# A change to a kernel

A Trainium2 kernel in raw Bass for eight cores. Each change is traced through the code before it is run; then its result is given, and at the end why.

## The inputs

The reference program's inputs, by name, type and shape, before any split over the cores:

~~~text
x: float32 [16, 128, 256]
ctx_2048: float32 [16, 128, 256]
mask_BxS2_bk0: bool [16, 128]
L0_attn_ln_g: float32 [256]
L0_attn_ln_b: float32 [256]
L0_attn_Wq: float32 [256, 256]
L0_attn_bq: float32 [256]
L0_attn_Wk: float32 [256, 256]
L0_attn_bk: float32 [256]
L0_attn_Wv: float32 [256, 256]
L0_attn_bv: float32 [256]
L0_attn_Wo: float32 [256, 256]
L0_attn_bo: float32 [256]
L0_xattn_norm_w: float32 [256]
L0_xattn_wq: float32 [256, 256]
L0_xattn_wk: float32 [256, 256]
L0_xattn_wv: float32 [256, 256]
L0_xattn_wo: float32 [256, 256]
L0_xattn_wg: float32 [256, 256]
L0_ffn_gate_w: float32 [8, 256]
L0_ffn_wd: float32 [8, 64, 256]
L0_ffn_bd: float32 [8, 64]
L0_ffn_wu: float32 [8, 256, 64]
L0_ffn_bu: float32 [8, 256]
L0_ffn_ws_d: float32 [64, 256]
L0_ffn_bs_d: float32 [64]
L0_ffn_ws_u: float32 [256, 64]
L0_ffn_bs_u: float32 [256]
~~~

## The kernel

This version passes the check below. Parts that the changes do not touch are left out, as marked.

~~~python
import concourse.bass as bass
from concourse import mybir
from contextlib import ExitStack
F32 = mybir.dt.float32
BF16 = mybir.dt.bfloat16
U8 = mybir.dt.uint8
ALU = mybir.AluOpType
ACT = mybir.ActivationFunctionType
AX = mybir.AxisListType
CORES = 8
BATCH = 16
NB = BATCH // CORES
P = 128
D = 256
KC = D // P
NH = 16
DH = D // NH
NR = 4
NJ = 2
HJ = NH // NJ
HP = HJ // 2
NE = 8
BD = 64
EC = NE * BD // P
HALF = KC * P
SCALE = DH ** -0.5
BIG = -1.0e30
EPS_LN = 1e-5
EPS_RMS = 1e-6
EPS_R = EPS_LN * EPS_RMS / (1.0 + EPS_RMS)
def decoder_layer(nc, x, ctx_in, mask_rows_in, mask_cols_in, cols_in, rows_in, wa_in, wo_a_in, wb_in, wdn_in,
                  wup_in, wsu_in, bsd_in, out):
    es = ExitStack()
    with es:
        def sb(name, shape, dt=F32):
            return es.enter_context(nc.sbuf_tensor(name, shape, dt))
        def sem(name):
            return es.enter_context(nc.semaphore(name))
        def each(name, shape, dt=F32):
            return [sb(f"{name}{b}", shape, dt) for b in range(NB)]
        def sems(names):
            return [[sem(f"{n}{b}") for b in range(NB)] for n in names.split()]
        identf = sb("identf", [P, P])
        identb = sb("identb", [P, P], BF16)
        ones = sb("ones", [P, P])
        warm_bf = sb("warm_bf", [P, P], BF16)
        neg_half = sb("neg_half", [P, 2])
        causal = sb("causal", [P, P], BF16)
        later = sb("later", [P, P], BF16)
        drop = sb("drop", [P, P], BF16)
        head_of = sb("head_of", [P, HP])
        head_row = sb("head_row", [P, HP, P], BF16)
        parity = sb("parity", [P, 2])
        wa = sb("wa", [P, 3, KC, D])
        wo_a = sb("wo_a", [P, KC, D])
        wb = sb("wb", [P, 5, KC, D])
        wdn = sb("wdn", [P, KC, NE * BD + BD + NE])
        wup = sb("wup", [P, EC, D])
        wsu = sb("wsu", [P, D])
        vecs = sb("vecs", [P, 5 * KC + EC])
        g_col, b_col, nw_col = (vecs[:, i * KC:(i + 1) * KC] for i in range(3))
        bq_col, bk_col = (vecs[:, i * KC:(i + 1) * KC] for i in range(3, 5))
        bd_col = vecs[:, 5 * KC:]
        nw_rms = sb("nw_rms", [P, KC])
        bsd_col = sb("bsd_col", [BD, 1])
        row_bc = sb("row_bc", [P, 3, D])
        mask_u8 = sb("mask_u8", [P, NB, P], U8)
        maskc_u8 = sb("maskc_u8", [P, NB], U8)
        mask_f = sb("mask_f", [P, NB, P])
        mask_any = sb("mask_any", [P, NB])
        none_valid = sb("none_valid", [P, NB])
        valid = sb("valid", [P, NB])
        counted = sb("counted", [P, NB])
        key_bias = sb("key_bias", [P, NB])
        mask_bf = sb("mask_bf", [P, NB, P], BF16)
        x_in, xn, x_bo = (each(n, [P, D]) for n in ("x_in", "xn", "x_bo"))
        c_t = sb("c_t", [P, NB, KC, P])
        t1, t2, t3 = (each(n, [P, KC, P]) for n in ("t1_", "t2_", "t3_"))
        q_a, q_b = (each(n, [P, KC, 2, P]) for n in ("q_a", "q_b"))
        k_a, k_b = (each(n, [P, KC, P]) for n in ("k_a", "k_b"))
        v_a, v_b = (each(n, [P, NH // 2, 3, DH]) for n in ("v_a", "v_b"))
        den_a = sb("den_a", [P, 3, DH])
        den_b = each("den_b", [P, 3, DH])
        nm = each("nm", [P, NR, 32], BF16)
        nmt = each("nmt", [P, P], BF16)
        e = each("e", [P, NR, KC, 2, P])
        rec = each("rec", [P, HALF])
        o_t = each("o_t", [P, KC, P])
        y_b, z_b, gate, x1, xr, x2, x2_b, o_out = (each(n, [P, D]) for n in (
            "y_b", "z_b", "gate", "x1_", "xr", "x2_", "x2_b", "o_out"))
        parts = sb("parts", [P, 4, NB, 12])
        mv_x, mv_a, mv_r, mv_b, mv_c = (each(n, [P, 2]) for n in ("mv_x", "mv_a", "mv_r", "mv_b", "mv_c"))
        rs_x, rs_a, rs_r, rs_b, rs_c = (each(n, [P, 1]) for n in ("rs_x", "rs_a", "rs_r", "rs_b", "rs_c"))
        warm = sb("warm", [P, 1])
        lg, top8, is_above, is_second, count, taken, chosen, share, comb = (
            each(n, [P, NE]) for n in "lg top8 is_above is_second count taken chosen share comb".split())
        middle, above = (each(n, [P, 1]) for n in ("middle", "above"))
        h, hc = (each(n, [P, EC, P]) for n in ("h", "hc"))
        hs = each("hs", [P, P])
        S = es.enter_context(nc.psum_tensor("S", [P, NR, KC, 2, P], F32))
        GA, GB = ([es.enter_context(nc.psum_tensor(f"{n}{b}", [P, 512], F32)) for b in range(NB)] for n in ("GA", "GB"))
        (vec_ld, mask_ld, c_ld, wq_ld, wk_ld, wv_ld, woa_ld, rows_ld, wkv_ld, wqg_ld, wob_ld, wdn_ld, wup_ld,
         wsu_ld, bsd_ld) = (sem(n) for n in "vec_ld mask_ld c_ld wq_ld wk_ld wv_ld woa_ld rows_ld wkv_ld wqg_ld "
                            "wob_ld wdn_ld wup_ld wsu_ld bsd_ld".split())
        x_ld, = sems("x_ld")
        out_st = sem("out_st")
        (warm_ok, fill_ok, ident_ok, pattern_ok, head_ok, rows_ok, keys_ok) = (
            sem(n) for n in "warm_ok fill_ok ident_ok pattern_ok head_ok rows_ok keys_ok".split())
        (max_mm, nm_ok, mt_mm, mt_sb, s_mm, e_ok, sum_mm, att_mm, o_ok, wo_mm) = sems(
            "max_mm nm_ok mt_mm mt_sb s_mm e_ok sum_mm att_mm o_ok wo_mm")
        (vex_ok, rsx_ok, xn_ok, xbo_ok, t1_mm, t1_sb, qa_mm, qa_sb, ka_mm, ka_sb, va_mm, vr_sb, va_sb, em_ok, ver_ok,
         rsr_ok, vea_ok, rsa_ok, rec_ok, xr_ok, x1_ok) = sems(
             "vex_ok rsx_ok xn_ok xbo_ok t1_mm t1_sb qa_mm qa_sb ka_mm ka_sb va_mm vr_sb va_sb em_ok ver_ok "
             "rsr_ok vea_ok rsa_ok rec_ok xr_ok x1_ok")
        (kb_mm, kb_sb, vb_mm, vb_sb, den_ok, t2_mm, t2_sb, qb_mm, qb_sb, gate_mm, gate_ok, veb_ok, rsb_ok, x2_ok,
         x2b_ok) = sems("kb_mm kb_sb vb_mm vb_sb den_ok t2_mm t2_sb qb_mm qb_sb gate_mm gate_ok veb_ok rsb_ok x2_ok x2b_ok")
        (t3_mm, t3_sb, lg_mm, lg_sb, mid_ok, share_ok, h_mm, h_ok, hs_mm, hs_ok, comb_ok, ct_mm, ct_sb, ce_mm, hc_ok,
         up_mm, vec_ok, rsc_ok, out_ok) = sems(
             "t3_mm t3_sb lg_mm lg_sb mid_ok share_ok h_mm h_ok hs_mm hs_ok comb_ok ct_mm ct_sb ce_mm hc_ok "
             "up_mm vec_ok rsc_ok out_ok")
        def job(n, j):
            return n * NJ + j + 1
        def chunks(t):
            return t.rearrange("p (c t) -> p c t", c=KC)
        def bank(r):
            return S[:, r, :, :, :].rearrange("p c a k -> p (c a k)")
        def up_bank(b):
            return (GA[0], bank(3))[b][:, 0:D]
        def spread_bank(b):
            return (GB[0], bank(1))[b]
        def turned(b):
            return GB[b][:, 0:P // 2].bitcast(BF16)
        def flat(t):
            return t.rearrange("p c t -> p (c t)")
        def pairs(t):
            return t.rearrange("p (h a d) -> p h a d", a=2, d=DH)
        block = es.enter_context(nc.Block())
        @block.sync
        def _(sp):
            def load(dst, src, loaded):
                sp.dma_start(dst, src).then_inc(loaded, 16)
            load(x_in[0][:, :], x[0], x_ld[0])
            load(wa[:, 0], wa_in[:, 0], wq_ld)
            load(x_in[1][:, :], x[1], x_ld[1])
            load(wa[:, 1], wa_in[:, 1], wk_ld)
            load(wa[:, 2], wa_in[:, 2], wv_ld)
            load(c_t[:, :, :, :], ctx_in, c_ld)
            load(wb[:, 2:4], wb_in[:, 2:4], wkv_ld)
            load(mask_u8[:, :, :].rearrange("p b k -> p (b k)"), mask_rows_in.to_broadcast([P, NB * P]), mask_ld)
            load(maskc_u8[:, :], mask_cols_in, mask_ld)
            load(wo_a[:, :, :], wo_a_in, woa_ld)
            load(row_bc[:, :, :].rearrange("p a n -> p (a n)"), rows_in.to_broadcast([P, 3 * D]), rows_ld)
            load(wb[:, 0:2], wb_in[:, 0:2], wqg_ld)
            load(wb[:, 4], wb_in[:, 4], wob_ld)
            load(wdn[:, :, :], wdn_in, wdn_ld)
            load(bsd_col[:, :], bsd_in, bsd_ld)
            load(wup[:, :, :], wup_in, wup_ld)
            load(wsu[:, :], wsu_in, wsu_ld)
            for b in range(NB):
                sp.wait_ge(out_ok[b], 1)
                sp.dma_start(out[b], o_out[b][:, :]).then_inc(out_st, 16)
            sp.wait_ge(out_st, 16 * NB)
        @block.gpsimd
        def _(pool):
            gp = nc.gpsimd
            def rstd(b, mv, rs, ve_ok, rs_ok):
                pool.wait_ge(ve_ok[b], 1)
                gp.tensor_tensor(rs[b][:, :], mv[b][:, 1:2], neg_half[:, 0:1], ALU.pow).then_inc(rs_ok[b], 1)
            def residual_a(b):
                if b == 0:
                    pool.wait_ge(rows_ld, 16)
                pool.wait_ge(xn_ok[b], 1)
                gp.tensor_tensor(x_bo[b][:, :], x_in[b][:, :], row_bc[:, 0, :], ALU.add).then_inc(xbo_ok[b], 1)
            def residual_c(b):
                pool.wait_ge(x2_ok[b], 1)
                gp.tensor_tensor(x2_b[b][:, :], x2[b][:, :], row_bc[:, 1, :], ALU.add).then_inc(x2b_ok[b], 1)
            def counted_keys(b):
                if b == 0:
                    pool.wait_ge(keys_ok, 1)
                gp.tensor_tensor(den_b[b][:, 0::2, :], den_a[:, 0::2, :],
                                 counted[:, b:b + 1].unsqueeze(1).to_broadcast([P, 2, DH]), ALU.mult).then_inc(den_ok[b], 1)
            def value_bias(b):
                if b == 0:
                    pool.wait_ge(rows_ld, 16)
                pool.wait_ge(vr_sb[b], 1)
                gp.tensor_tensor(v_a[b][:, :, 0::2, :], v_a[b][:, :, 0::2, :], pairs(row_bc[:, 2, :]), ALU.add).then_inc(va_sb[b], 1)
            def drop_later_keys(b):
                pool.wait_ge(e_ok[b], job(0, 0))
                weights = e[b][:, 0:2, :, :, :].rearrange("p r c a q -> p (r c a) q")
                gp.affine_select(out=weights, in_=weights, compare_op=ALU.is_ge, fill=0.0, base=0, pattern=[[0, HJ], [1, P]],
                                 channel_multiplier=-1).then_inc(em_ok[b], 1)
            gp.memset(identf[:, :], 0.0)
            gp.memset(identb[:, :], 0.0).then_inc(ident_ok, 1)
            pool.wait_ge(ident_ok, 1)
            for ident in (identf, identb):
                last = gp.affine_select(out=ident[:, :], in_=ident[:, :], compare_op=ALU.not_equal, fill=1.0,
                                        base=0, pattern=[[-1, P]], channel_multiplier=1)
            last.then_inc(ident_ok, 1)
            gp.memset(causal[:, :], 0.0)
            gp.memset(later[:, :], 0.0).then_inc(pattern_ok, 1)
            for b in range(NB):
                gp.memset(v_a[b][:, :, 1, :], 0.0)
                gp.memset(v_b[b][:, :, 1, :], 0.0)
                gp.memset(den_b[b][:, 1, :], 0.0).then_inc(den_ok[b], 1)
            pool.wait_ge(pattern_ok, 1)
            gp.affine_select(out=causal[:, :], in_=causal[:, :], compare_op=ALU.is_ge, fill=BIG,
                             base=0, pattern=[[-1, P]], channel_multiplier=1)
            gp.affine_select(out=later[:, :], in_=later[:, :], compare_op=ALU.is_ge, fill=BIG,
                             base=0, pattern=[[1, P]], channel_multiplier=-1).then_inc(pattern_ok, 1)
            pool.wait_ge(fill_ok, 1)
            rstd(0, mv_x, rs_x, vex_ok, rsx_ok)
            rstd(1, mv_x, rs_x, vex_ok, rsx_ok)
# ... lines 213 to 219 left out
            rstd(0, mv_a, rs_a, vea_ok, rsa_ok)
            drop_later_keys(1)
            rstd(1, mv_r, rs_r, ver_ok, rsr_ok)
            rstd(1, mv_a, rs_a, vea_ok, rsa_ok)
            counted_keys(1)
            rstd(0, mv_b, rs_b, veb_ok, rsb_ok)
            residual_c(0)
            rstd(1, mv_b, rs_b, veb_ok, rsb_ok)
            residual_c(1)
            rstd(0, mv_c, rs_c, vec_ok, rsc_ok)
            rstd(1, mv_c, rs_c, vec_ok, rsc_ok)
        @block.scalar
        def _(act):
            ac = nc.scalar
            act.dma_start(vecs[:, :], cols_in).then_inc(vec_ld, 16)
            act.wait_ge(fill_ok, 1)
            ac.activation(warm[:, :], neg_half[:, 0:1], ACT.Exp)
            act.wait_ge(head_ok, 1)
            ac.activation(head_row[:, :, :], head_of[:, :].unsqueeze(2).to_broadcast([P, HP, P]), ACT.Copy).then_inc(rows_ok, 1)
            act.wait_ge(vec_ld, 16)
            def normed_a(b):
                act.wait_ge(t1_mm[b], 1)
                ac.activation(t1[b][:, 0, :], GA[b][:, 0:P], ACT.Identity, scale=g_col[:, 0:1],
                              bias=b_col[:, 0:1]).then_inc(t1_sb[b], 1)
            def keys_a(b):
                act.wait_ge(ka_mm[b], 1)
                for c in range(KC):
                    last = ac.activation(k_a[b][:, c, :], GA[b][:, c * P:(c + 1) * P], ACT.Identity, bias=bk_col[:, c:c + 1])
                last.then_inc(ka_sb[b], 1)
            def values_a(b):
                act.wait_ge(va_mm[b], 1)
                ac.activation(v_a[b][:, :, 0::2, :], pairs(GA[b][:, 0:D]), ACT.Copy).then_inc(vr_sb[b], 1)
            def values_b(b):
                if b == 0:
                    act.wait_ge(keys_ok, 1)
                act.wait_ge(vb_mm[b], 1)
                ac.activation(v_b[b][:, :, 0::2, :], pairs(GA[b][:, 0:D]), ACT.Copy,
                              scale=valid[:, b:b + 1]).then_inc(vb_sb[b], 1)
            def keys_b(b):
                act.wait_ge(kb_mm[b], 1)
                ac.activation(flat(k_b[b][:, :, :]), GA[b][:, 0:HALF], ACT.Copy).then_inc(kb_sb[b], 1)
            def turned_maxima(n, b):
                act.wait_ge(mt_mm[b], n + 1)
                ac.activation(nmt[b][:, :], turned(b), ACT.Copy).then_inc(mt_sb[b], 1)
            def weights(n, b, j):
                act.wait_ge(s_mm[b], n + 1)
                ac.activation(e[b][:, 2 * j:2 * j + 2, :, :, :].rearrange("p r c a q -> p (r c a q)"),
                              S[:, 2 * j:2 * j + 2, :, :, :].rearrange("p r c a q -> p (r c a q)"), ACT.Exp,
                              scale=SCALE, bias=(0.0, key_bias[:, b:b + 1])[n]).then_inc(e_ok[b], 1)
            def gate_b(b):
                act.wait_ge(gate_mm[b], 1)
                ac.activation(gate[b][:, :], GA[b][:, 0:D], ACT.Tanh, scale=0.5).then_inc(gate_ok[b], 1)
            def share_of_two(b):
                act.wait_ge(mid_ok[b], 1)
                ac.activation(share[b][:, :], lg[b][:, :], ACT.Tanh, bias=middle[b][:, :]).then_inc(share_ok[b], 1)
            def turned_weights(b):
                act.wait_ge(ct_mm[b], 1)
                ac.activation(hs[b][BD:BD + NE, :], bank(2)[0:NE, 0:P], ACT.Copy).then_inc(ct_sb[b], 1)
            def turned_x2():
                act.wait_ge(t3_mm[1], 1)
                ac.activation(t3[1][:, 0, :], GA[1][:, 0:P], ACT.Copy).then_inc(t3_sb[1], 1)
            def shared_inner(b):
                if b == 0:
                    act.wait_ge(bsd_ld, 16)
                act.wait_ge(hs_mm[b], 1)
                ac.activation(hs[b][0:BD, :], GB[b][0:BD, 0:P], ACT.Gelu, bias=bsd_col[:, :]).then_inc(hs_ok[b], 1)
            def inner(b):
                act.wait_ge(h_mm[b], 1)
                for j in range(EC):
                    last = ac.activation(h[b][:, j, :], GA[b][:, j * P:(j + 1) * P], ACT.Gelu, bias=bd_col[:, j:j + 1])
                last.then_inc(h_ok[b], 1)
            def last_weights():
                weights(1, 1, 1)
                ac.activation(warm[:, :], neg_half[:, 0:1], ACT.Gelu)
# ... lines 294 to 327 left out
        def _(dve):
            v = nc.vector
            def statistics(b, i, y):
                v.bn_stats(parts[:, i, b, 0:6], y)
                dve.drain()
            def gathered(b, i, mv, ve_ok):
                v.bn_aggr(mv[b][:, :], parts[:, i, b, 0:9 + 3 * (i == 1)]).then_inc(ve_ok[b], 1)
            def normed(dst, y, mv, rs):
                return v.tensor_scalar(dst, y, mv[:, 0:1], rs[:, 0:1], ALU.subtract, ALU.mult)
            def statistics_x(b):
                dve.wait_ge(x_ld[b], 16)
                statistics(b, 0, x_in[b][:, :])
                gathered(b, 0, mv_x, vex_ok)
            def norm_x(b):
                dve.wait_ge(rsx_ok[b], 1)
                normed(xn[b][:, :], x_in[b][:, :], mv_x[b], rs_x[b]).then_inc(xn_ok[b], 1)
            def normed_a(b):
                dve.wait_ge(t1_mm[b], 1)
                v.tensor_scalar(t1[b][:, 1, :], GB[b][:, 0:P], g_col[:, 1:2], b_col[:, 1:2], ALU.mult,
                                ALU.add).then_inc(t1_sb[b], 1)
            def queries_a(b):
                dve.wait_ge(qa_mm[b], 1)
                for c in range(KC):
                    last = v.scalar_tensor_tensor(out=q_a[b][:, c, :, :],
                                                  in0=GB[b][:, c * P:(c + 1) * P].unsqueeze(1).to_broadcast([P, 2, P]),
                                                  scalar=bq_col[:, c:c + 1], in1=parity[:, :].unsqueeze(2).to_broadcast([P, 2, P]),
                                                  op0=ALU.add, op1=ALU.mult)
                last.then_inc(qa_sb[b], 1)
            def normed_b(b):
                dve.wait_ge(t2_mm[b], 1)
                v.tensor_tensor(t2[b][:, :, :], chunks(GB[b][:, 0:HALF]), nw_rms[:, :].unsqueeze(2).to_broadcast([P, KC, P]),
                                ALU.mult).then_inc(t2_sb[b], 1)
            def queries_b(b):
                dve.wait_ge(qb_mm[b], 1)
                for a in range(2):
                    last = v.tensor_scalar(q_b[b][:, :, a, :], chunks(GB[b][:, 0:HALF]), parity[:, a:a + 1], None, ALU.mult)
                last.then_inc(qb_sb[b], 1)
            def maxima(n, b):
                dve.wait_ge(max_mm[b], n + 1)
                v.tensor_reduce(nm[b][:, :, 0:HP], S[:, :, :, :, :].rearrange("p r c a k -> p r (c a) k"),
                                op=ALU.max, axis=AX.X, negate=True).then_inc(nm_ok[b], 1)
            def attended(n, b):
                dve.wait_ge(sum_mm[b], n + 1)
                v.reciprocal(rec[b][:, :], GA[b][:, 0:HALF]).then_inc(rec_ok[b], 1)
                dve.drain()
                dve.wait_ge(att_mm[b], n + 1)
                v.tensor_tensor(flat(o_t[b][:, :, :]), GB[b][:, 0:HALF], rec[b][:, :], ALU.mult).then_inc(o_ok[b], 1)
            def statistics_a(b):
                dve.wait_ge(wo_mm[b], 1)
                statistics(b, 1, GA[b][:, 0:D])
                v.bn_aggr(mv_r[b][:, :], parts[:, 1, b, 0:9]).then_inc(ver_ok[b], 1)
                gathered(b, 1, mv_a, vea_ok)
            def norm_a(b):
                dve.wait_ge(rsr_ok[b], 1)
                normed(xr[b][:, :], GA[b][:, 0:D], mv_r[b], rs_r[b]).then_inc(xr_ok[b], 1)
                dve.wait_ge(rsa_ok[b], 1)
                normed(x1[b][:, :], GA[b][:, 0:D], mv_a[b], rs_a[b]).then_inc(x1_ok[b], 1)
            def add_b(b):
                dve.wait_ge(gate_ok[b], 1)
                dve.wait_ge(wo_mm[b], 2)
                v.scalar_tensor_tensor(out=z_b[b][:, :], in0=gate[b][:, :], scalar=1.0, in1=GB[b][:, 0:D],
                                       op0=ALU.add, op1=ALU.mult)
                dve.drain()
                v.scalar_tensor_tensor(out=y_b[b][:, :], in0=z_b[b][:, :], scalar=0.5, in1=x1[b][:, :],
                                       op0=ALU.mult, op1=ALU.add)
                dve.drain()
                statistics(b, 2, y_b[b][:, :])
                gathered(b, 2, mv_b, veb_ok)
            def norm_b(b):
                dve.wait_ge(rsb_ok[b], 1)
                normed(x2[b][:, :], y_b[b][:, :], mv_b[b], rs_b[b]).then_inc(x2_ok[b], 1)
            def turned_x2(b):
                dve.wait_ge(t3_mm[b], 1)
                if b == 0:
                    v.tensor_copy(t3[b][:, 0, :], GA[b][:, 0:P]).then_inc(t3_sb[b], 1)
                v.tensor_copy(t3[b][:, 1, :], GB[b][:, 0:P]).then_inc(t3_sb[b], 1)
            def router(b):
                dve.wait_ge(lg_mm[b], 1)
# ... lines 406 to 410 left out
                v.scalar_tensor_tensor(out=middle[b][:, :], in0=largest, scalar=second, in1=neg_half[:, 0:1],
                                       op0=ALU.add, op1=ALU.mult).then_inc(mid_ok[b], 1)
                v.tensor_scalar(is_second[b][:, :], lg[b][:, :], second, 0.5, ALU.is_equal, ALU.mult)
                v.tensor_scalar(above[b][:, :], largest, second, 0.5, ALU.is_gt, ALU.mult)
# ... lines 415 to 422 left out
            def router_weights(b):
                dve.drain()
                dve.wait_ge(share_ok[b], 1)
                v.scalar_tensor_tensor(out=comb[b][:, :], in0=share[b][:, :], scalar=1.0, in1=chosen[b][:, :],
                                       op0=ALU.add, op1=ALU.mult).then_inc(comb_ok[b], 1)
            def weighted(b):
                dve.wait_ge(h_ok[b], 1)
                dve.wait_ge(ce_mm[b], 1)
                for half in range(2):
                    v.tensor_tensor(flat(hc[b][:, 2 * half:2 * half + 2, :]), flat(h[b][:, 2 * half:2 * half + 2, :]),
                                    spread_bank(b)[:, 2 * half * P:(2 * half + 2) * P], ALU.mult).then_inc(hc_ok[b], 1)
            def statistics_c(b):
                dve.wait_ge(up_mm[b], 1)
                statistics(b, 3, up_bank(b))
                gathered(b, 3, mv_c, vec_ok)
            def norm_c(b):
                dve.wait_ge(rsc_ok[b], 1)
                normed(o_out[b][:, :], up_bank(b), mv_c[b], rs_c[b]).then_inc(out_ok[b], 1)
            def masks():
                dve.wait_ge(mask_ld, 32)
                v.tensor_copy(mask_f[:, :, :], mask_u8[:, :, :])
                v.tensor_copy(valid[:, :], maskc_u8[:, :])
                dve.drain()
                v.tensor_reduce(mask_any[:, :], mask_f[:, :, :], op=ALU.max, axis=AX.X)
                dve.drain()
                v.tensor_scalar(none_valid[:, :], mask_any[:, :], -1.0, 1.0, ALU.mult, ALU.add)
                dve.drain()
                v.tensor_tensor(counted[:, :], valid[:, :], none_valid[:, :], ALU.max)
                for b in range(NB):
                    v.tensor_scalar(mask_bf[:, b, :], mask_f[:, b, :], none_valid[:, b:b + 1], 1.0, ALU.max, ALU.subtract)
                dve.drain()
                v.tensor_scalar(key_bias[:, :], counted[:, :], -BIG, BIG, ALU.mult, ALU.add).then_inc(keys_ok, 1)
            def norm_weight():
                dve.wait_ge(vec_ld, 16)
                v.tensor_scalar(nw_rms[:, :], nw_col, (1.0 + EPS_RMS) ** -0.5, None, ALU.mult)
            v.memset(warm_bf[:, :], 1.0).then_inc(warm_ok, 1)
            v.memset(parts[:, :, :, :], 0.0)
            v.memset(neg_half[:, :], -0.5)
            v.memset(ones[:, :], 1.0)
            v.memset(den_a[:, 0::2, :], 1.0)
            v.memset(den_a[:, 1, :], 0.0)
            dve.drain()
            for i in (0, 2, 3):
                v.memset(parts[:, i, :, 8:9], D * EPS_LN)
            v.memset(parts[:, 1, :, 8:9], D * EPS_R)
            v.memset(parts[:, 1, :, 11:12], D * (EPS_LN - EPS_R))
            for b in range(NB):
                v.memset(nm[b][:, :, :], 0.0)
                last = v.memset(hs[b][:, :], 0.0)
            last.then_inc(fill_ok, 1)
            dve.wait_ge(ident_ok, 2)
            v.reduce_sum(head_of[:, :], identf[:, :].rearrange("p (r h) -> p h r", h=32)[:, 0:HP, :],
                         axis=AX.X).then_inc(head_ok, 1)
            v.reduce_sum(parity[:, :], identf[:, :].rearrange("p (r a d) -> p a r d", a=2, d=DH), axis=AX.XY)
            v.memset(drop[:, :], -BIG / 32).then_inc(fill_ok, 1)
            statistics_x(0)
            norm_x(0)
            norm_weight()
            statistics_x(1)
            normed_a(0)
            norm_x(1)
            normed_a(1)
            queries_a(0)
            maxima(0, 0)
            queries_a(1)
            masks()
            attended(0, 0)
            maxima(0, 1)
            statistics_a(0)
            norm_a(0)
            normed_b(0)
            queries_b(0)
# ... lines 495 to 520 left out
        def _(pe):
            mm = nc.tensor.matmul
            def project_t(dst, w, src, m):
                for k in range(KC):
                    last = mm(dst, w[:, k, m * P:(m + 1) * P], src[:, k, :], start=(k == 0), stop=(k == KC - 1))
                return last
            def project(dst, src, w):
                for k in range(KC):
                    last = mm(dst, src[:, k, :], w[:, k, :], start=(k == 0), stop=(k == KC - 1))
                return last
            def turn(banks, src):
                for k, dst in enumerate(banks):
                    last = nc.tensor.transpose(dst[:, 0:P], src[:, k * P:(k + 1) * P], identf[:, :])
                return last
            def high(t):
                return t.bitcast(BF16)[:, 1::2]
            def keep_clock(r, n):
                for _ in range(n):
                    mm(bank(r).rearrange("p (n k) -> p n k", k=P), warm_bf[:, :],
                       warm_bf[:, :].unsqueeze(1).to_broadcast([P, 4, P]), start=True, stop=True)
            def turn_x(b):
                pe.wait_ge(xn_ok[b], 1)
                turn((GA[b], GB[b]), xn[b]).then_inc(t1_mm[b], 1)
            def query_a(b):
                pe.wait_ge(t1_sb[b], 2)
                if b == 0:
                    pe.wait_ge(wq_ld, 16)
                for c in range(KC):
                    last = project_t(GB[b][:, c * P:(c + 1) * P], wa[:, 0], t1[b], c)
                last.then_inc(qa_mm[b], 1)
            def key_a(b):
                if b == 0:
                    pe.wait_ge(wk_ld, 16)
                for c in range(KC):
                    last = project_t(GA[b][:, c * P:(c + 1) * P], wa[:, 1], t1[b], c)
                last.then_inc(ka_mm[b], 1)
            def value_a(b):
                pe.wait_ge(ka_sb[b], 1)
                if b == 0:
                    pe.wait_ge(wv_ld, 16)
                project(GA[b][:, 0:D], t1[b], wa[:, 2]).then_inc(va_mm[b], 1)
            def high_products(q, k):
                for c in range(KC):
                    for a in range(2):
                        for r in range(NR):
                            g = slice(32 * r, 32 * r + 32)
                            last = mm(S[:, r, c, a, :], high(q[g, c, a, :]), high(k[g, c, :]),
                                      start=False, stop=True, skip_group_check=True)
                return last
            def every_head(r):
                return S[:, r, :, :, :].rearrange("p c a k -> p (c a) k")
            def causal_a(b):
                if b == 0:
                    pe.wait_ge(pattern_ok, 2)
                for r in range(NR):
                    if b == 1 and r % 2 == 0:
                        pe.wait_ge(e_ok[0], job(0, r // 2))
                    mm(every_head(r), identb[:, :], causal[:, :].unsqueeze(1).to_broadcast([P, 4, P]), start=True, stop=False,
                       skip_group_check=True)
            def maxima_a(b):
                pe.wait_ge(qa_sb[b], 1)
                pe.wait_ge(ka_sb[b], 1)
                high_products(q_a[b], k_a[b]).then_inc(max_mm[b], 1)
            def turn_maxima(n, b):
                pe.wait_ge(nm_ok[b], n + 1)
                if n == 1:
                    pe.wait_ge(qb_sb[b], 1)
                nc.tensor.transpose(turned(b), nm[b][:, :, :].rearrange("p r h -> p (r h)"), identb[:, :]).then_inc(mt_mm[b], 1)
            def scores(n, b):
                q, k = ((q_a, k_a), (q_b, k_b))[n]
# ... lines 591 to 601 left out
                if n == 0 and b == 0:
                    pe.wait_ge(rows_ok, 1)
                for h in range(HP):
                    for r in range(NR):
# ... lines 606 to 623 left out
            def attend_a(b):
                pe.wait_ge(em_ok[b], 1)
                pe.wait_ge(e_ok[b], job(0, 1))
                pe.wait_ge(den_ok[b], 1)
                pe.wait_ge(va_sb[b], 1)
                pe.wait_ge(vb_sb[b], 1)
                attend(0, b)
            def residual_a(b):
                pe.wait_ge(xbo_ok[b], 1)
                pe.wait_ge(rec_ok[b], 1)
                mm(GA[b][:, 0:D], identf[:, :], x_bo[b][:, :], start=True, stop=False)
            def out_a(b):
                pe.wait_ge(o_ok[b], 1)
                for k in range(KC):
                    last = mm(GA[b][:, 0:D], o_t[b][:, k, :], wo_a[:, k, :], start=False, stop=(k == KC - 1))
                last.then_inc(wo_mm[b], 1)
            def key_b(b):
                if b == 0:
                    pe.wait_ge(wkv_ld, 16)
                    pe.wait_ge(c_ld, 16)
                pe.wait_ge(vr_sb[b], 1)
                for c in range(KC):
                    last = project_t(GA[b][:, c * P:(c + 1) * P], wb[:, 2], c_t[:, b], c)
                last.then_inc(kb_mm[b], 1)
            def value_b(b):
                pe.wait_ge(kb_sb[b], 1)
                project(GA[b][:, 0:D], c_t[:, b], wb[:, 3]).then_inc(vb_mm[b], 1)
            def turn_xr(b):
                pe.wait_ge(xr_ok[b], 1)
                turn((GB[b][:, 0:P], GB[b][:, P:2 * P]), xr[b]).then_inc(t2_mm[b], 1)
            def query_b(b):
                if b == 0:
                    pe.wait_ge(wqg_ld, 16)
                pe.wait_ge(t2_sb[b], 1)
                for c in range(KC):
                    last = project_t(GB[b][:, c * P:(c + 1) * P], wb[:, 0], t2[b], c)
                last.then_inc(qb_mm[b], 1)
            def gate_b(b):
                pe.wait_ge(x1_ok[b], 1)
                project(GA[b][:, 0:D], t2[b], wb[:, 1]).then_inc(gate_mm[b], 1)
            def masked_b(b):
                if b == 0:
                    pe.wait_ge(keys_ok, 1)
                    pe.wait_ge(fill_ok, 2)
                pe.wait_ge(e_ok[1 - b], job(b, NJ - 1))
                for r in range(NR):
                    g = slice(32 * r, 32 * r + 32)
                    mm(every_head(r), drop[g, :], mask_bf[g, b, :].unsqueeze(1).to_broadcast([32, 4, P]), start=True, stop=False,
                       skip_group_check=True)
            def maxima_b(b):
                pe.wait_ge(qb_sb[b], 1)
                pe.wait_ge(kb_sb[b], 1)
                high_products(q_b[b], k_b[b]).then_inc(max_mm[b], 1)
            def attend_b(b):
                pe.wait_ge(e_ok[b], job(1, NJ - 1))
                pe.wait_ge(den_ok[b], 2)
                pe.wait_ge(gate_ok[b], 1)
                attend(1, b)
            def out_b(b):
                if b == 0:
                    pe.wait_ge(wob_ld, 16)
                pe.wait_ge(o_ok[b], 2)
                project(GB[b][:, 0:D], o_t[b], wb[:, 4]).then_inc(wo_mm[b], 1)
            def turn_x2(b):
                pe.wait_ge(x2_ok[b], 1)
                turn((GA[b], GB[b]), x2[b]).then_inc(t3_mm[b], 1)
            def logits(b):
                if b == 0:
                    pe.wait_ge(wdn_ld, 16)
                    pe.wait_ge(e_ok[1], job(1, 0))
                else:
                    pe.wait_ge(lg_sb[0], 1)
                pe.wait_ge(t3_sb[b], 2)
                project(bank(1)[:, 0:NE], t3[b], wdn[:, :, NE * BD + BD:]).then_inc(lg_mm[b], 1)
            def down(b, part):
                for j in part:
                    for k in range(KC):
                        last = mm(GA[b][:, j * P:(j + 1) * P], wdn[:, k, j * P:(j + 1) * P], t3[b][:, k, :],
                                  start=(k == 0), stop=(k == KC - 1))
                if j == EC - 1:
                    last.then_inc(h_mm[b], 1)
            def shared_down(b):
                for k in range(KC):
                    last = mm(GB[b][0:BD, 0:P], wdn[:, k, NE * BD:NE * BD + BD], t3[b][:, k, :],
                              start=(k == 0), stop=(k == KC - 1))
                last.then_inc(hs_mm[b], 1)
            def spread(b):
                if b == 0:
                    pe.wait_ge(hs_ok[0], 1)
                    pe.wait_ge(e_ok[1], job(1, 1))
                pe.wait_ge(comb_ok[b], 1)
                for n in range(NE):
                    j, rows = n // 2, slice(n % 2 * BD, n % 2 * BD + BD)
                    last = mm(spread_bank(b)[rows, j * P:(j + 1) * P], comb[b][:, n:n + 1].to_broadcast([P, BD]), identf[:, :],
                              start=True, stop=True)
                last.then_inc(ce_mm[b], 1)
            def turn_comb(b):
                if b == 0:
                    pe.wait_ge(e_ok[1], job(1, 1))
                else:
                    pe.wait_ge(ct_sb[0], 1)
                pe.wait_ge(comb_ok[b], 1)
                nc.tensor.transpose(bank(2)[0:NE, 0:P], comb[b][:, :], identf[:, :]).then_inc(ct_mm[b], 1)
            def up_shared(b):
                if b == 0:
                    pe.wait_ge(wsu_ld, 16)
                pe.wait_ge(ct_sb[b], 1)
                pe.wait_ge(hs_ok[b], 1)
                mm(up_bank(b), hs[b][:, :], wsu[:, :], start=False, stop=False)
            def residual_c(b):
                pe.wait_ge(x2b_ok[b], 1)
                if b == 0:
                    pe.wait_ge(h_ok[0], 1)
                mm(up_bank(b), identf[:, :], x2_b[b][:, :], start=True, stop=False)
            def up(b, j):
                if b == 0:
                    pe.wait_ge(wup_ld, 16)
                pe.wait_ge(hc_ok[b], j // 2 + 1)
                last = mm(up_bank(b), hc[b][:, j, :], wup[:, j, :], start=False, stop=(j == EC - 1))
                if j == EC - 1:
                    last.then_inc(up_mm[b], 1)
            pe.wait_ge(warm_ok, 1)
            keep_clock(3, 10)
            keep_clock(3, 2)
            causal_a(0)
            pe.wait_ge(ident_ok, 2)
            turn_x(0)
            query_a(0)
            turn_x(1)
            key_a(0)
            query_a(1)
            maxima_a(0)
            value_a(0)
            key_a(1)
# ... lines 758 to 817 left out
def kernel(x, ctx_2048, mask_BxS2_bk0, L0_attn_ln_g, L0_attn_ln_b, L0_attn_Wq, L0_attn_bq, L0_attn_Wk,
# ... lines 819 to 824 left out
    A = np.asarray
    def k_rows(*ws):
        w = np.concatenate(ws, axis=1)
        return w.reshape(-1, P, w.shape[1]).transpose(1, 0, 2)
    def matrices(*ws):
        return np.stack([k_rows(w) for w in ws], axis=1)
    def columns(*vs):
        return np.concatenate([A(v).reshape(-1, P) for v in vs]).T
    wd, wu, mask = A(L0_ffn_wd), A(L0_ffn_wu), A(mask_BxS2_bk0)
    split = [
        ("x", A(x).reshape(CORES, NB, P, D)),
        ("ctx", A(ctx_2048).reshape(CORES, NB, P, KC, P).transpose(0, 4, 1, 3, 2)),
        ("mask_rows", mask.reshape(CORES, 1, NB * P)),
        ("mask_cols", mask.reshape(CORES, NB, P).transpose(0, 2, 1)),
    ]
    repeated = [
        ("vectors", columns(L0_attn_ln_g, L0_attn_ln_b, L0_xattn_norm_w, L0_attn_bq, L0_attn_bk, L0_ffn_bd)),
        ("rows", np.concatenate([A(L0_attn_bo), A(L0_ffn_bs_u), A(L0_attn_bv)])[None]),
        ("wa", matrices(A(L0_attn_Wq), A(L0_attn_Wk), A(L0_attn_Wv))),
        ("wo_a", k_rows(A(L0_attn_Wo))),
        ("wb", matrices(A(L0_xattn_wq).T, A(L0_xattn_wg).T, A(L0_xattn_wk).T, A(L0_xattn_wv).T, A(L0_xattn_wo).T)),
        ("wdn", k_rows(wd.reshape(-1, D).T, A(L0_ffn_ws_d).T, A(L0_ffn_gate_w).T)),
        ("wup", k_rows(wu.transpose(0, 2, 1).reshape(-1, D))),
        ("wsu", np.concatenate([A(L0_ffn_ws_u).T, A(L0_ffn_bu), np.zeros((P - BD - NE, D), np.float32)])),
        ("bsd", A(L0_ffn_bs_d)[:, None]),
    ]
    nc = bacc.Bacc("TRN2", target_bir_lowering=False, num_devices=CORES)
    in_maps, args = [{} for _ in range(CORES)], []
    for name, a in split + repeated:
        own = [np.ascontiguousarray(part) for part in a] if name in dict(split) else [np.ascontiguousarray(a)] * CORES
        for in_map, part in zip(in_maps, own):
            in_map[f"in_{name}"] = part
        args.append(nc.dram_tensor(f"in_{name}", own[0].shape, mybir.dt.from_np(own[0].dtype), kind="ExternalInput").ap())
    out = nc.dram_tensor("out", (NB, P, D), F32, kind="ExternalOutput").ap()
# ... lines 859 to 862 left out
~~~

## The check

Each version is built for the chip and then run in the instruction-level simulator with its race detector on. The run must end, and the outputs must be finite and agree with the reference within bounds. A version can fail by a data race, a semaphore race, a deadlock, NaN or inf, wrong values, a read of memory that it has not written, or a refusal by the build. The simulator fills memory that was never written with NaN and refuses most reads of bytes that still belong to an earlier tile. The race detector takes semaphore waits and drains, with what follows from them, as order. Queue order serves between TensorE's matmuls and transposes, except in the row-tile case below; on another engine it does not order a compute instruction's write after an earlier compute instruction's read, whatever the distance. It also counts as data races, when nothing orders them, two engines on one PSUM bank and 32-partition quadrant, reads included; two matmuls from different row tiles of one tiling mode into one bank and quadrant; and two Pool instructions in which different Q7 cores both read or both write the same 16 partitions, the cores being counted from each operand's start partition. A wait on an engine's compute instruction covers its earlier compute instructions. Most reads of SBUF or PSUM bytes last written under another tensor's name are refused, padding included.

## Change 1, to the kernel above

~~~diff
--- before.py
+++ after.py
@@ -28,7 +28,7 @@
 EPS_LN = 1e-5
 EPS_RMS = 1e-6
 EPS_R = EPS_LN * EPS_RMS / (1.0 + EPS_RMS)
-def decoder_layer(nc, x, ctx_in, mask_rows_in, mask_cols_in, cols_in, rows_in, wa_in, wo_a_in, wb_in, wdn_in,
+def decoder_layer(nc, x, ctx_in, mask_in, cols_in, rows_in, wa_in, wo_a_in, wb_in, wdn_in,
                   wup_in, wsu_in, bsd_in, out):
     es = ExitStack()
     with es:
@@ -47,7 +47,6 @@
         neg_half = sb("neg_half", [P, 2])
         causal = sb("causal", [P, P], BF16)
         later = sb("later", [P, P], BF16)
-        drop = sb("drop", [P, P], BF16)
         head_of = sb("head_of", [P, HP])
         head_row = sb("head_row", [P, HP, P], BF16)
         parity = sb("parity", [P, 2])
@@ -63,16 +62,16 @@
         bd_col = vecs[:, 5 * KC:]
         nw_rms = sb("nw_rms", [P, KC])
         bsd_col = sb("bsd_col", [BD, 1])
-        row_bc = sb("row_bc", [P, 3, D])
-        mask_u8 = sb("mask_u8", [P, NB, P], U8)
-        maskc_u8 = sb("maskc_u8", [P, NB], U8)
-        mask_f = sb("mask_f", [P, NB, P])
-        mask_any = sb("mask_any", [P, NB])
-        none_valid = sb("none_valid", [P, NB])
+        row_bc = sb("row_bc", [P, 2, D])
+        mask_u8 = sb("mask_u8", [P, P], U8)
+        mask_f = sb("mask_f", [P, P])
+        mask_any = sb("mask_any", [P, 1])
+        none_valid = sb("none_valid", [P, 1])
+        mask_rows = sb("mask_rows", [P, 2, P], BF16)
         valid = sb("valid", [P, NB])
         counted = sb("counted", [P, NB])
         key_bias = sb("key_bias", [P, NB])
-        mask_bf = sb("mask_bf", [P, NB, P], BF16)
+        mask_bf = sb("mask_bf", [P, P], BF16)
         x_in, xn, x_bo = (each(n, [P, D]) for n in ("x_in", "xn", "x_bo"))
         c_t = sb("c_t", [P, NB, KC, P])
         t1, t2, t3 = (each(n, [P, KC, P]) for n in ("t1_", "t2_", "t3_"))
@@ -86,8 +85,8 @@
         e = each("e", [P, NR, KC, 2, P])
         rec = each("rec", [P, HALF])
         o_t = each("o_t", [P, KC, P])
-        y_b, z_b, gate, x1, xr, x2, x2_b, o_out = (each(n, [P, D]) for n in (
-            "y_b", "z_b", "gate", "x1_", "xr", "x2_", "x2_b", "o_out"))
+        y_b, z_b, gate, x1, xr, x2, o_out = (each(n, [P, D]) for n in (
+            "y_b", "z_b", "gate", "x1_", "xr", "x2_", "o_out"))
         parts = sb("parts", [P, 4, NB, 12])
         mv_x, mv_a, mv_r, mv_b, mv_c = (each(n, [P, 2]) for n in ("mv_x", "mv_a", "mv_r", "mv_b", "mv_c"))
         rs_x, rs_a, rs_r, rs_b, rs_c = (each(n, [P, 1]) for n in ("rs_x", "rs_a", "rs_r", "rs_b", "rs_c"))
@@ -104,16 +103,16 @@
                             "wob_ld wdn_ld wup_ld wsu_ld bsd_ld".split())
         x_ld, = sems("x_ld")
         out_st = sem("out_st")
-        (warm_ok, fill_ok, ident_ok, pattern_ok, head_ok, rows_ok, keys_ok) = (
-            sem(n) for n in "warm_ok fill_ok ident_ok pattern_ok head_ok rows_ok keys_ok".split())
+        (warm_ok, clear_ok, fill_ok, ident_ok, pattern_ok, head_ok, rows_ok, mask_ok, cols_mm, keys_ok) = (
+            sem(n) for n in "warm_ok clear_ok fill_ok ident_ok pattern_ok head_ok rows_ok mask_ok cols_mm keys_ok".split())
         (max_mm, nm_ok, mt_mm, mt_sb, s_mm, e_ok, sum_mm, att_mm, o_ok, wo_mm) = sems(
             "max_mm nm_ok mt_mm mt_sb s_mm e_ok sum_mm att_mm o_ok wo_mm")
         (vex_ok, rsx_ok, xn_ok, xbo_ok, t1_mm, t1_sb, qa_mm, qa_sb, ka_mm, ka_sb, va_mm, vr_sb, va_sb, em_ok, ver_ok,
          rsr_ok, vea_ok, rsa_ok, rec_ok, xr_ok, x1_ok) = sems(
              "vex_ok rsx_ok xn_ok xbo_ok t1_mm t1_sb qa_mm qa_sb ka_mm ka_sb va_mm vr_sb va_sb em_ok ver_ok "
              "rsr_ok vea_ok rsa_ok rec_ok xr_ok x1_ok")
-        (kb_mm, kb_sb, vb_mm, vb_sb, den_ok, t2_mm, t2_sb, qb_mm, qb_sb, gate_mm, gate_ok, veb_ok, rsb_ok, x2_ok,
-         x2b_ok) = sems("kb_mm kb_sb vb_mm vb_sb den_ok t2_mm t2_sb qb_mm qb_sb gate_mm gate_ok veb_ok rsb_ok x2_ok x2b_ok")
+        (kb_mm, kb_sb, vb_mm, vb_sb, den_ok, t2_mm, t2_sb, qb_mm, qb_sb, gate_mm, gate_ok, veb_ok, rsb_ok, x2_ok) = sems(
+            "kb_mm kb_sb vb_mm vb_sb den_ok t2_mm t2_sb qb_mm qb_sb gate_mm gate_ok veb_ok rsb_ok x2_ok")
         (t3_mm, t3_sb, lg_mm, lg_sb, mid_ok, share_ok, h_mm, h_ok, hs_mm, hs_ok, comb_ok, ct_mm, ct_sb, ce_mm, hc_ok,
          up_mm, vec_ok, rsc_ok, out_ok) = sems(
              "t3_mm t3_sb lg_mm lg_sb mid_ok share_ok h_mm h_ok hs_mm hs_ok comb_ok ct_mm ct_sb ce_mm hc_ok "
@@ -144,12 +143,10 @@
             load(x_in[1][:, :], x[1], x_ld[1])
             load(wa[:, 1], wa_in[:, 1], wk_ld)
             load(wa[:, 2], wa_in[:, 2], wv_ld)
+            load(row_bc[:, :, :].rearrange("p a n -> p (a n)"), rows_in.to_broadcast([P, 2 * D]), rows_ld)
             load(c_t[:, :, :, :], ctx_in, c_ld)
             load(wb[:, 2:4], wb_in[:, 2:4], wkv_ld)
-            load(mask_u8[:, :, :].rearrange("p b k -> p (b k)"), mask_rows_in.to_broadcast([P, NB * P]), mask_ld)
-            load(maskc_u8[:, :], mask_cols_in, mask_ld)
             load(wo_a[:, :, :], wo_a_in, woa_ld)
-            load(row_bc[:, :, :].rearrange("p a n -> p (a n)"), rows_in.to_broadcast([P, 3 * D]), rows_ld)
             load(wb[:, 0:2], wb_in[:, 0:2], wqg_ld)
             load(wb[:, 4], wb_in[:, 4], wob_ld)
             load(wdn[:, :, :], wdn_in, wdn_ld)
@@ -171,9 +168,6 @@
                     pool.wait_ge(rows_ld, 16)
                 pool.wait_ge(xn_ok[b], 1)
                 gp.tensor_tensor(x_bo[b][:, :], x_in[b][:, :], row_bc[:, 0, :], ALU.add).then_inc(xbo_ok[b], 1)
-            def residual_c(b):
-                pool.wait_ge(x2_ok[b], 1)
-                gp.tensor_tensor(x2_b[b][:, :], x2[b][:, :], row_bc[:, 1, :], ALU.add).then_inc(x2b_ok[b], 1)
             def counted_keys(b):
                 if b == 0:
                     pool.wait_ge(keys_ok, 1)
@@ -183,7 +177,7 @@
                 if b == 0:
                     pool.wait_ge(rows_ld, 16)
                 pool.wait_ge(vr_sb[b], 1)
-                gp.tensor_tensor(v_a[b][:, :, 0::2, :], v_a[b][:, :, 0::2, :], pairs(row_bc[:, 2, :]), ALU.add).then_inc(va_sb[b], 1)
+                gp.tensor_tensor(v_a[b][:, :, 0::2, :], v_a[b][:, :, 0::2, :], pairs(row_bc[:, 1, :]), ALU.add).then_inc(va_sb[b], 1)
             def drop_later_keys(b):
                 pool.wait_ge(e_ok[b], job(0, 0))
                 weights = e[b][:, 0:2, :, :, :].rearrange("p r c a q -> p (r c a) q")
@@ -223,15 +217,16 @@
             rstd(1, mv_a, rs_a, vea_ok, rsa_ok)
             counted_keys(1)
             rstd(0, mv_b, rs_b, veb_ok, rsb_ok)
-            residual_c(0)
             rstd(1, mv_b, rs_b, veb_ok, rsb_ok)
-            residual_c(1)
             rstd(0, mv_c, rs_c, vec_ok, rsc_ok)
             rstd(1, mv_c, rs_c, vec_ok, rsc_ok)
         @block.scalar
         def _(act):
             ac = nc.scalar
             act.dma_start(vecs[:, :], cols_in).then_inc(vec_ld, 16)
+            act.wait_ge(clear_ok, 1)
+            for r in range(NR):
+                act.dma_start(mask_u8[32 * r:32 * r + NB, :], mask_in).then_inc(mask_ld, 16)
             act.wait_ge(fill_ok, 1)
             ac.activation(warm[:, :], neg_half[:, 0:1], ACT.Exp)
             act.wait_ge(head_ok, 1)
@@ -439,23 +434,27 @@
                 dve.wait_ge(rsc_ok[b], 1)
                 normed(o_out[b][:, :], up_bank(b), mv_c[b], rs_c[b]).then_inc(out_ok[b], 1)
             def masks():
-                dve.wait_ge(mask_ld, 32)
-                v.tensor_copy(mask_f[:, :, :], mask_u8[:, :, :])
-                v.tensor_copy(valid[:, :], maskc_u8[:, :])
-                dve.drain()
-                v.tensor_reduce(mask_any[:, :], mask_f[:, :, :], op=ALU.max, axis=AX.X)
+                dve.wait_ge(mask_ld, 16 * NR)
+                v.tensor_copy(mask_f[:, :], mask_u8[:, :])
+                v.tensor_copy(mask_rows[:, 0, :], mask_u8[:, :])
+                dve.drain()
+                v.tensor_reduce(mask_any[:, :], mask_f[:, :], op=ALU.max, axis=AX.X)
                 dve.drain()
                 v.tensor_scalar(none_valid[:, :], mask_any[:, :], -1.0, 1.0, ALU.mult, ALU.add)
                 dve.drain()
-                v.tensor_tensor(counted[:, :], valid[:, :], none_valid[:, :], ALU.max)
-                for b in range(NB):
-                    v.tensor_scalar(mask_bf[:, b, :], mask_f[:, b, :], none_valid[:, b:b + 1], 1.0, ALU.max, ALU.subtract)
-                dve.drain()
-                v.tensor_scalar(key_bias[:, :], counted[:, :], -BIG, BIG, ALU.mult, ALU.add).then_inc(keys_ok, 1)
+                v.tensor_scalar(mask_rows[:, 1, :], mask_f[:, :], none_valid[:, :], None, ALU.max)
+                dve.drain()
+                v.tensor_scalar(mask_bf[:, :], mask_rows[:, 1, :], 1.0, -BIG, ALU.subtract, ALU.mult).then_inc(mask_ok, 1)
+            def mask_columns():
+                dve.wait_ge(cols_mm, 1)
+                v.tensor_copy(valid[:, :], GB[1][:, 0:NB])
+                v.tensor_copy(counted[:, :], GB[1][:, NB:2 * NB])
+                v.tensor_scalar(key_bias[:, :], GB[1][:, NB:2 * NB], 1.0, -BIG, ALU.subtract, ALU.mult).then_inc(keys_ok, 1)
             def norm_weight():
                 dve.wait_ge(vec_ld, 16)
                 v.tensor_scalar(nw_rms[:, :], nw_col, (1.0 + EPS_RMS) ** -0.5, None, ALU.mult)
             v.memset(warm_bf[:, :], 1.0).then_inc(warm_ok, 1)
+            v.memset(mask_u8[:, :], 0).then_inc(clear_ok, 1)
             v.memset(parts[:, :, :, :], 0.0)
             v.memset(neg_half[:, :], -0.5)
             v.memset(ones[:, :], 1.0)
@@ -468,24 +467,24 @@
             v.memset(parts[:, 1, :, 11:12], D * (EPS_LN - EPS_R))
             for b in range(NB):
                 v.memset(nm[b][:, :, :], 0.0)
-                last = v.memset(hs[b][:, :], 0.0)
+                last = v.memset(hs[b][:, :], 1.0)
             last.then_inc(fill_ok, 1)
             dve.wait_ge(ident_ok, 2)
             v.reduce_sum(head_of[:, :], identf[:, :].rearrange("p (r h) -> p h r", h=32)[:, 0:HP, :],
                          axis=AX.X).then_inc(head_ok, 1)
             v.reduce_sum(parity[:, :], identf[:, :].rearrange("p (r a d) -> p a r d", a=2, d=DH), axis=AX.XY)
-            v.memset(drop[:, :], -BIG / 32).then_inc(fill_ok, 1)
             statistics_x(0)
             norm_x(0)
+            masks()
             norm_weight()
             statistics_x(1)
             normed_a(0)
+            mask_columns()
             norm_x(1)
             normed_a(1)
             queries_a(0)
             maxima(0, 0)
             queries_a(1)
-            masks()
             attended(0, 0)
             maxima(0, 1)
             statistics_a(0)
@@ -539,8 +538,15 @@
                     mm(bank(r).rearrange("p (n k) -> p n k", k=P), warm_bf[:, :],
                        warm_bf[:, :].unsqueeze(1).to_broadcast([P, 4, P]), start=True, stop=True)
             def turn_x(b):
+                if b == 1:
+                    pe.wait_ge(keys_ok, 1)
                 pe.wait_ge(xn_ok[b], 1)
                 turn((GA[b], GB[b]), xn[b]).then_inc(t1_mm[b], 1)
+            def mask_columns():
+                pe.wait_ge(mask_ok, 1)
+                for i in range(2):
+                    last = mm(GB[1][:, i * NB:(i + 1) * NB], mask_rows[0:32, i, :], identb[0:32, 0:NB], start=True, stop=True)
+                last.then_inc(cols_mm, 1)
             def query_a(b):
                 pe.wait_ge(t1_sb[b], 2)
                 if b == 0:
@@ -663,12 +669,12 @@
                 project(GA[b][:, 0:D], t2[b], wb[:, 1]).then_inc(gate_mm[b], 1)
             def masked_b(b):
                 if b == 0:
-                    pe.wait_ge(keys_ok, 1)
-                    pe.wait_ge(fill_ok, 2)
+                    pe.wait_ge(mask_ok, 1)
+                    pe.wait_ge(rows_ok, 1)
                 pe.wait_ge(e_ok[1 - b], job(b, NJ - 1))
                 for r in range(NR):
                     g = slice(32 * r, 32 * r + 32)
-                    mm(every_head(r), drop[g, :], mask_bf[g, b, :].unsqueeze(1).to_broadcast([32, 4, P]), start=True, stop=False,
+                    mm(every_head(r), head_row[g, b, :], mask_bf[g, :].unsqueeze(1).to_broadcast([32, 4, P]), start=True, stop=False,
                        skip_group_check=True)
             def maxima_b(b):
                 pe.wait_ge(qb_sb[b], 1)
@@ -731,10 +737,9 @@
                 pe.wait_ge(hs_ok[b], 1)
                 mm(up_bank(b), hs[b][:, :], wsu[:, :], start=False, stop=False)
             def residual_c(b):
-                pe.wait_ge(x2b_ok[b], 1)
                 if b == 0:
                     pe.wait_ge(h_ok[0], 1)
-                mm(up_bank(b), identf[:, :], x2_b[b][:, :], start=True, stop=False)
+                mm(up_bank(b), identf[:, :], x2[b][:, :], start=True, stop=False)
             def up(b, j):
                 if b == 0:
                     pe.wait_ge(wup_ld, 16)
@@ -748,6 +753,7 @@
             causal_a(0)
             pe.wait_ge(ident_ok, 2)
             turn_x(0)
+            mask_columns()
             query_a(0)
             turn_x(1)
             key_a(0)
@@ -834,18 +840,17 @@
     split = [
         ("x", A(x).reshape(CORES, NB, P, D)),
         ("ctx", A(ctx_2048).reshape(CORES, NB, P, KC, P).transpose(0, 4, 1, 3, 2)),
-        ("mask_rows", mask.reshape(CORES, 1, NB * P)),
-        ("mask_cols", mask.reshape(CORES, NB, P).transpose(0, 2, 1)),
+        ("mask", mask.reshape(CORES, NB, P)),
     ]
     repeated = [
         ("vectors", columns(L0_attn_ln_g, L0_attn_ln_b, L0_xattn_norm_w, L0_attn_bq, L0_attn_bk, L0_ffn_bd)),
-        ("rows", np.concatenate([A(L0_attn_bo), A(L0_ffn_bs_u), A(L0_attn_bv)])[None]),
+        ("rows", np.concatenate([A(L0_attn_bo), A(L0_attn_bv)])[None]),
         ("wa", matrices(A(L0_attn_Wq), A(L0_attn_Wk), A(L0_attn_Wv))),
         ("wo_a", k_rows(A(L0_attn_Wo))),
         ("wb", matrices(A(L0_xattn_wq).T, A(L0_xattn_wg).T, A(L0_xattn_wk).T, A(L0_xattn_wv).T, A(L0_xattn_wo).T)),
         ("wdn", k_rows(wd.reshape(-1, D).T, A(L0_ffn_ws_d).T, A(L0_ffn_gate_w).T)),
         ("wup", k_rows(wu.transpose(0, 2, 1).reshape(-1, D))),
-        ("wsu", np.concatenate([A(L0_ffn_ws_u).T, A(L0_ffn_bu), np.zeros((P - BD - NE, D), np.float32)])),
+        ("wsu", np.concatenate([A(L0_ffn_ws_u).T, A(L0_ffn_bu), A(L0_ffn_bs_u)[None], np.zeros((P - BD - NE - 1, D), np.float32)])),
         ("bsd", A(L0_ffn_bs_d)[:, None]),
     ]
     nc = bacc.Bacc("TRN2", target_bir_lowering=False, num_devices=CORES)
~~~

### Trace

1. The diff, in order.
- The signature takes `mask_in` instead of two mask inputs.
- `drop` goes.
- `row_bc` becomes [P,2,D]; `mask_u8` and `mask_f` become [P,P]; `mask_any` and `none_valid` become [P,1]; `mask_rows` [P,2,P] bf16 is new; `mask_bf` becomes [P,P]; `x2_b` goes.
- Semaphores `clear_ok`, `mask_ok` and `cols_mm` are new; `x2b_ok` goes.
- SP: the row load moves up at width 2*D, and the mask loads leave.
- Pool: `residual_c` goes, and `value_bias` reads row 1.
- ACT: four mask DMAs are issued after `clear_ok`.
- DVE: `masks` is rewritten and moved up, `mask_columns` is added, `hs` is filled with 1.0, and the `drop` memset with its `fill_ok` increment goes.
- PE: `mask_columns` writes GB[1], `turn_x(1)` waits `keys_ok`, `masked_b` uses `head_row`, and `residual_c` reads `x2`.
- Host: one mask array, rows = bo and bv, and bs_u as a row of `wsu`.

2. Host order and shapes. The input names run x, ctx, mask, vectors, rows, wa..., matching `x, ctx_in, mask_in, cols_in, rows_in`. The call itself is in omitted `kernel` lines, which the diff leaves as they were. `rows` is 2*256 = 512 wide, as is the broadcast. Row 0 is bo, read by Pool `residual_a`; row 1 is bv, read by `value_bias`. `wsu` has 64 + 8 + 1 + 55 = 128 rows.

3. Does the clear of `mask_u8` collide with the DMAs? `v.memset(mask_u8[:, :], 0).then_inc(clear_ok, 1)` comes before `act.wait_ge(clear_ok, 1)`. The DMAs write partitions 0-1, 32-33, 64-65 and 96-97, which are disjoint. Each adds 16 to `mask_ld`, and the reader waits 16*4 = 64, the full sum. The Trainium skill's DMA page warns that a partial count proves nothing when DMAs share a semaphore; here no partial count is used. All 128 rows have been written under this name.

4. `masks()` by hand. `mask_f` and `mask_rows[:,0]` are copies, then a drain. `mask_any` is followed by a drain, `none_valid` by a drain, `mask_rows[:,1] = max(mask, none_valid)` by a drain, then `(m-1)*1e30`. Every DVE read of a DVE result has a drain before it. Rows 0 and 1 of each quadrant give 0 or -1e30. A zero row such as 5 has any = 0, none_valid = 1, m = 1 and result 0. A batch with no valid key gives 0 throughout, as before. Everything is finite in bf16.

5. PE `mask_columns`. Are the operands legal? lhsT `mask_rows[0:32, i, :]` is [32,128] bf16 and rhs `identb[0:32, 0:2]` is [32,2] bf16, so the output is [128,2] fp32 in GB[1]. Column b is row b of the mask: i=0 gives columns 0:2, i=1 gives 2:4. `identb` is covered by `pe.wait_ge(ident_ok, 2)` just before `turn_x(0)`. Both matmuls have start=True in one bank; the second clears only bits, not data, per the Trainium skill's PSUM page, and neither column pair is accumulated on later. Both use row tile 0, so the row-tile conflict does not arise.

6. DVE `mask_columns` waits `cols_mm` 1 and reads GB[1][:,0:2] and [:,2:4]. `valid` is the raw mask, `counted` is max(mask, none_valid), and `key_bias` is (counted-1)*1e30, equal to the old counted*1e30-1e30 at 0 and 1. Each instruction has one PSUM input. `keys_ok` rides on the last, which covers the earlier two.

7. Can PE touch GB[1] while DVE reads it? Between them PE runs only `query_a(0)`, which writes GB[0]. Then `turn_x(1)` has `pe.wait_ge(keys_ok, 1)` before writing GA[1] and GB[1]. This also orders the 32-row matmuls before the full-height transpose through a semaphore. Closed.

8. Deadlock? DVE: statistics_x(0), norm_x(0), masks, norm_weight, statistics_x(1), normed_a(0), mask_columns, norm_x(1). PE: turn_x(0) needs `xn_ok[0]`; mask_columns needs `mask_ok`; query_a(0) needs `t1_sb[0]` 2; turn_x(1) needs `keys_ok` and `xn_ok[1]`. normed_a(0) needs `t1_mm[0]`, given before PE waits for `mask_ok`. DVE waits for `cols_mm`, and PE has nothing before it that needs later DVE work. ACT waits `clear_ok`, then `fill_ok`, both from the DVE preamble; its DMAs precede the `head_ok` wait. DVE's `vec_ld` and `mask_ld` waits rest only on those. No cycle.

9. Did moving `masks` away from before `attended(0, 0)` remove a needed drain? `parity` and `nw_rms` are written early; `statistics_x(0)` and `statistics_x(1)` drain after them before queries_a or normed_b read. `queries_a(1)` writes q_a[1], and `attended(0,0)` reads PSUM and its own `rec` after its own drain. Nothing hangs on the old drains.

10. `masked_b`. `head_of[p, h]` sums identity entries over quadrants, hence 1 where p mod 32 = h. `head_row[g, b, :]` is 1 only on row b of quadrant r, and b is 0 or 1 within HP=4. The product is mask_bf[32r+b] on every query row: the same 0 or -1e30. `rows_ok` covers `head_row` and `mask_ok` covers `mask_bf`. K stays 32 with one bank per r, so each bank sees its own row tile.

11. Readers of mask columns: `values_b(0)` and `counted_keys(0)` wait `keys_ok`. `weights(1, b, j)` reads `key_bias`; its `s_mm` comes from PE after `turn_x(1)`, which waited `keys_ok`. Ordered.

12. `fill_ok` now reaches 1. Printed waits in Pool and ACT are for 1, and the wait for 2 in `masked_b` is deleted. No other printed wait asks for 2.

13. `hs`. Rows 0:64 get Gelu, rows 64:72 the turned weights, row 72 stays 1.0 and multiplies bs_u; rows 73:127 multiply zeros. ACT waited `fill_ok` before writing, and `ct_sb`/`hs_ok` bring PE behind it. Does bs_u still enter once? `x2_b` held it before, and now `x2` alone is added. Once.

14. `residual_c` lost `x2b_ok`. Who orders PE's read of `x2[b]`? For b=0, `h_ok[0]` follows `h_mm[0]`, `t3` and `x2_ok[0]`. For b=1 it depends on `turn_x2(1)`, which waits `x2_ok[1]`, coming earlier on PE. The main PE sequence is left out there, so that placement cannot be read. Bank 3 also needs ACT's last exponential finished; `x2_ok[1]` implies it through `attend_b(1)`'s wait, and `spread(0)` waits `e_ok[1]` too. Any placement after those closes both.

15. Space and semaphores. SBUF falls. Semaphores: 15+2+1+10+20+42+28+38 = 156 against 155 before, below the 256 on the core, of which some are reserved.

16. No fault follows from printed lines. The riskiest new access is the borrowed GB[1], closed by `pe.wait_ge(keys_ok, 1)` in `turn_x(1)`; the remaining doubt is the unseen place of `residual_c(1)`. The forecast is a pass; a data race there would be the alternative.

Verdict before the run: it passes the check (chance of passing: 85 in 100).

### Result

The version failed with a data race.

~~~text
RaceCondition: Single-core race (core 0)
READ(wo_a) without proper synchronization with prior op WRITE(wo_a) that updates woa_ld to 16, but this READ only waited on woa_ld >= 0. The prior op is SDMA packets on HWDGE queue of SP (qSPDynamicHW) engines 0,1,2,3,4,5,6,7,8,9,10,11,12,13,14,15 (#8 on engine 0).
Prior Instruction I-60 :  SP DMACopy out=[dt.float32@wo_a_set:[[512, 128], [1, 512]]] in=[dt.float32@in_wo_a_set:[[512, 128], [1, 512]]] queue=qSPDynamicHW mode=Copy oob_is_err=True cce_op=AluOpType.bypass single_packet=False ant_dge_precooked=True  update:S[woa_ld]+=16
Current Instruction I-606 :  PE Matmult wait:S[o_ok0]>=1 out=[dt.float32@GA0_set:[[512, 128], [1, 256]]] in=[dt.float32@wo_a_set:[[512, 128], [1, 256]], dt.float32@o_t0_set:[[256, 128], [1, 128]]] start_tensor_calc=False stop_tensor_calc=False tile_size=(128, 128) tile_position=(0, 0) 
~~~

## Trying a fix

The message says that PE's I-606, writing GA0 after `o_ok0`, reads `wo_a` with `woa_ld` known only as >= 0, while the SP load I-60 adds 16. `out_a` waits for `o_ok[b]` alone, and no printed line waits for `woa_ld`. Before the change, the row load followed the `wo_a` load on SP's queue, both spread over 16 engines. Its completion increments land after earlier writes of each engine, so `rows_ld` 16, through Pool's `residual_a`, `xbo_ok` and PE's `residual_a`, also covered `wo_a`. Change 1 moved the row load above `c_t`, hence before `wo_a`, and ended that cover. A repair must order the full load before `out_a`. A direct wait there keeps the early row load. Every other load semaphore has a printed wait.

~~~diff
--- before.py
+++ after.py
@@ -640,4 +640,5 @@
                 mm(GA[b][:, 0:D], identf[:, :], x_bo[b][:, :], start=True, stop=False)
             def out_a(b):
+                pe.wait_ge(woa_ld, 16)
                 pe.wait_ge(o_ok[b], 1)
                 for k in range(KC):
~~~

The wait asks for the full 16 of the only load on `woa_ld`, so both batches' matmuls follow all of `wo_a`. SP issues that load without any wait, hence no deadlock, and no space or semaphore is added. What may still show is a fault hidden behind this race: the lost `x2b_ok` wait before `residual_c(1)`, whose place is left out, is the main doubt. A pass is expected. Chance of passing: 88 in 100.

The patched version passed the check.

The run confirms that the full wait orders both batches' reads of `wo_a`; the patched version was not run on a chip. It cures the fault, and the early row load stays. Of the two waits, the one in the later `out_a` call is redundant but harmless. Moving the `wo_a` load back ahead of the row load on SP should restore the old cover, but that was not run. No fault showed at `residual_c(1)`, the forecast's doubt, which rests on left-out lines.

## Why change 1 failed

The rule that decides the case is that of the Trainium skill's DMA page: a DMA's data has landed once its full count arrives, and a completion increment also lands after earlier writes of the same engine. So the wait for the later row load stood in for one on `wo_a` only while it followed `wo_a` on SP's queue and ran on all of its engines. On a chip, the failing version could multiply stale `wo_a`; whether its timing ever exposes this was not run.

The trace in hindsight. Step 1 recorded that "the row load moves up", and step 2 tested it only for width and row index: "`rows` is 2*256 = 512 wide, as is the broadcast." No step asked what the old position ordered.

Listing each load semaphore against its printed waits, before any run, would have left one without a partner: `woa_ld`. The left-out lines could have held its wait, but that was a doubt to name, and a larger one than the place of `residual_c(1)`.

Step 9 did ask this kind of question about the drains of the moved `masks()`; the moved DMA needed the same. Step 16's "The riskiest new access is the borrowed GB[1]" and its remaining doubt, the place of `residual_c(1)`, both point away from the fault. Its "No fault follows from printed lines" was said without having looked for a wait on `woa_ld`.

To carry over. When a DMA load is moved earlier on its queue, list the loads it used to follow and find, for each, a wait before its first reader that still covers it: for the full count on its own semaphore, or on that of a load that still follows it and runs on all of its engines. A load semaphore that is incremented but never waited on is a sign that its load may lean on a later load's wait.
